# A change to a kernel

A Trainium2 kernel in raw Bass. Each change is traced through the code before it is run; then its result is given, and at the end why.

## The inputs

From the reference program:

~~~python
kernel_name = 'mk_xattn_seq_d2_seqx_r8_557a71'
~~~

The reference program's inputs, by name, type and shape:

~~~text
x: float32 [2, 512, 160]
ctx_2048: float32 [2, 154, 256]
fside_S_0: float32 [512]
L0_xattn_W_q: float32 [160, 160]
L0_xattn_W_k: float32 [256, 160]
L0_xattn_W_v: float32 [256, 160]
L0_xattn_W_k_ip: float32 [256, 160]
L0_xattn_W_v_ip: float32 [256, 160]
L0_xattn_W_out: float32 [160, 160]
L0_xattn_b_out: float32 [160]
L1_xattn_a1_wq: float32 [160, 1280]
L1_xattn_a1_wk: float32 [160, 1280]
L1_xattn_a1_wv: float32 [160, 1280]
L1_xattn_a1_wo: float32 [1280, 160]
L1_xattn_a1_bo: float32 [160]
L1_xattn_a2_wq: float32 [160, 1280]
L1_xattn_a2_wk: float32 [256, 1280]
L1_xattn_a2_wv: float32 [256, 1280]
L1_xattn_a2_wo: float32 [1280, 160]
L1_xattn_a2_bo: float32 [160]
L1_xattn_ff_w1: float32 [160, 1280]
L1_xattn_ff_b1: float32 [1280]
L1_xattn_ff_w2: float32 [640, 160]
L1_xattn_ff_b2: float32 [160]
L1_xattn_ln1_g: float32 [160]
L1_xattn_ln1_b: float32 [160]
L1_xattn_ln2_g: float32 [160]
L1_xattn_ln2_b: float32 [160]
L1_xattn_ln3_g: float32 [160]
L1_xattn_ln3_b: float32 [160]
~~~

## The kernel

This version passes the check below. Parts that the changes do not touch are left out, as marked.

~~~python
import concourse.bass as bass
from concourse import mybir
from contextlib import ExitStack
B, S, C = 2, 512, 160
T, E = 154, 256
NIP = 4
TT = T - NIP
HEADS = 20
P = 128
QT = S // P
NT = B * QT
N = B * S
CT = C - P
# ... lines 14 to 17 left out
PAIRS = HEADS // 2
G4 = HEADS // 4
FF = 4 * C
FCH = FF // P
# ... lines 22 to 29 left out
EPS_LN = 1e-5
TINY = 1e-30
SEM_SCALE = 0.5
def cross_attention_block_kernel(nc, A, out):
# ... lines 34 to 38 left out
    with ExitStack() as stack:
# ... lines 40 to 48 left out
        ident = sb("ident", [P, P])
        X = sb("X", [P, NT, C])
        nTm, nTt = sb("nTm", [P, N]), sb("nTt", [3 * CT, N])
        var, root = sb("var", [P, NT]), sb("root", [P, NT])
        bn6, mv, rstd = sb("bn6", [P, NT, 6]), sb("mv", [P, NT, 2]), sb("rstd", [P, NT])
        gcol = sb("gcol", [P, 12])
        scrap = sb("scrap", [P, 1])
# ... lines 56 to 104 left out
        XN = sb("XN", [P, NT, C + 2 * CT])
        nTh, nTl, nT3 = sb("nTh", [P, N], F32R), sb("nTl", [P, N], F32R), sb("nT3", [3 * CT, N], F32R)
# ... lines 107 to 143 left out
        by_act, by_dve = sem("by_act"), sem("by_dve")
        hi_ready = sem("hi_ready")
        dve_step = sem("dve_step")
# ... lines 147 to 149 left out
        square_ready, root_ready = sem("square_ready"), sem("root_ready")
# ... lines 151 to 167 left out
        def make(pe, name):
            k = index[name]
            if 8 <= k < index["n1_m0"]:
                taken(pe, USES[k - 8][0])
            return bank_of(name)
        def taken(eng, name):
            eng.wait_ge(by_act if USES[index[name]][1] == "act" else by_dve, count[name])
        def made(eng, name):
            eng.wait_ge(ps_ready, index[name] + 1)
            return bank_of(name)
# ... lines 178 to 182 left out
        xn_ready, xn3_ready, bias_added = sem("xn_ready"), sem("xn3_ready"), sem("bias_added")
        nh_ready, nl_ready = sem("nh_ready"), sem("nl_ready")
        names = ("raw", "rawo", "w", "wv", "wo", "s", "m", "p", "pt", "t", "ph", "pd", "pv", "rden", "rsp", "o",
                 "kh", "kc", "qh", "vh", "misc6", "misc7", "taken6", "taken7")
        at = [{n: sem(f"{n}_{kind}") for n in names} for kind in ("self", "cross")]
# ... lines 188 to 223 left out
        def finish(a, kind, ins):
            ins.then_inc(at[a][f"misc{ {n: bk for n, _, bk in MISC[a]}[kind] }"], 1)
# ... lines 226 to 229 left out
        def take(a, kind, ins):
            ins.then_inc(at[a][f"taken{ {n: bk for n, _, bk in MISC[a]}[kind] }"], 1)
        def gone(eng, a, i, v, kind):
            bk, n = shared(a, i, v, kind)
            reach(eng, at[a][f"taken{bk}"], n)
# ... lines 235 to 237 left out
        def _(sp):
# ... lines 239 to 249 left out
            for k in range(3):
                for j, v in enumerate(("g", "b")):
                    col = A[f"L1_xattn_ln{k + 1}_{v}"].rearrange("(c a) -> c a", a=1)
                    sp.dma_start(gcol[:, 4 * k + j:4 * k + j + 1], col[0:P, :]).then_inc(loaded_small, 16)
# ... lines 254 to 285 left out
            sp.wait_ge(xn_ready, 2 * B)
            ff1 = A["L1_xattn_ff_w1"]
            sp.dma_start(f1raw[:, :], ff1[0:P, :]).then_inc(ff_raw, 16)
            for k in range(3):
                sp.dma_start(f1rawt[k * CT:(k + 1) * CT, :], ff1[P:C, :]).then_inc(ff_raw, 16)
# ... lines 291 to 293 left out
            rows = out.rearrange("b (t p) c -> p (b t) c", p=P)
            for k, t in enumerate(range(0, NT, 3)):
                n = min(3, NT - t)
                sp.wait_ge(x_final, k + 1)
                sp.dma_start(rows[:, t:t + n, :], X[:, t:t + n, :]).then_inc(stored, 16)
            sp.wait_ge(stored, 16 * 3)
        @block.gpsimd
        def _(pool):
            steps = 0
# ... lines 303 to 307 left out
            def link(ins):
                nonlocal steps
                steps += 1
                ins.then_inc(pool_step, 1)
                pool.wait_ge(pool_step, steps)
# ... lines 313 to 321 left out
            pool.wait_ge(pool_step, steps)
# ... lines 323 to 328 left out
            for c in range(EC):
                pool.tensor_copy(ipR[:, c, :, :, :], cT[:, c, :, TT:T].rearrange("p b (h n) -> p b h n", h=1)
                                 .broadcast_to([P, B, HEADS, NIP])).then_inc(ip_ready, 1)
            for c in range(EC):
                for b in range(B):
                    pool.tensor_copy(cT4[:, c, b, :, 0:TTAIL],
                                     cT[:, c, b, P:T].rearrange("p (j n) -> p j n", j=1)
                                     .broadcast_to([P, 4, TTAIL])).then_inc(ip_ready, 1)
            def split_weights(names, q, before):
                for n in names:
                    pool.tensor_copy(wh[n][:, :], raw[n][:, :]).then_inc(q["w"], 1)
                    pool.tensor_copy(w3[n][:, :], rawt[n][0:3 * CT, :]).then_inc(q["w"], 1)
# ... lines 341 to 359 left out
            def queries0(i, n):
                if inside(i, 0, 1, QT):
# ... lines 362 to 366 left out
                    pool.tensor_copy(qs0[:, b, g, :], QT0[:, g, bass.ds(i * P + b * S, P)]).then_inc(q0_ready, 1)
# ... lines 368 to 396 left out
            pool.tensor_tensor(X[:, :, :], X[:, :, :], brow[:, 0:1, :].broadcast_to([P, NT, C]), ALU.add)\
                .then_inc(bias_added, 1)
# ... lines 399 to 403 left out
            def after_norm(k):
                pool.wait_ge(xn_ready, B * (k + 1))
                pool.tensor_tensor(X[:, :, :], X[:, :, :], brow[:, k + 1:k + 2, :].broadcast_to([P, NT, C]),
                                   ALU.add).then_inc(bias_added, 1)
            def spread(a, i, b):
# ... lines 409 to 415 left out
                pool.tensor_copy(rsp[:, :, :, :], rden[:, b, :, :].rearrange("p t (h o) -> p t h o", o=1)
                                 .broadcast_to([P, QT, 2, D1])).then_inc(q["rsp"], 1)
# ... lines 418 to 434 left out
            def value_weights2(i):
                if inside(i, 0, 1, PAIRS):
# ... lines 437 to 440 left out
                    for c, src in enumerate((raw, rawt)):
# ... lines 442 to 447 left out
            def ff_weights(i, n):
                if not isinstance(i, int) or i < PAIRS - 1:
# ... lines 450 to 455 left out
                elif n == 2:
                    pool.wait_ge(ff_w, 2)
                    low = slice(0, CT)
                    pool.tensor_tensor(f13[low, :], f1rawt[low, :], f13[low, :].bitcast(F32), ALU.subtract)\
                        .then_inc(ff_w, 1)
                else:
                    pool.tensor_tensor(f1l[:, :], f1raw[:, :], f1h[:, :].bitcast(F32), ALU.subtract)\
# ... lines 463 to 473 left out
                ff_weights(i, 3)
                tails2(i, 4)
                tails2(i, 5)
            bk, n = shared(0, PAIRS - 1, 0, "v")
# ... lines 478 to 486 stand in the diff
        def _(act):
            def copy(out_, in_, **kw):
                return act.activation(out_, in_, ACT.Copy, **kw)
            act.wait_ge(square_ready, 1)
            act.activation(ips[:, 3:4], ips[:, 1:2], ACT.Sqrt).then_inc(root_ready, 1)
            for c in range(EC):
                copy(cT[:, c, :, :], made(act, f"cT{c}")[:, 0:B * T].rearrange("p (b t) -> p b t", b=B))\
# ... lines 494 to 496 left out
            for h in range(B):
                copy(nTm[:, h * S:(h + 1) * S], made(act, f"x_m{h}")).then_inc(by_act, 1)
            for dst, src in [(wke[:, k, c, :, 0:24], wkv0[:, k, c, :]) for k in range(2) for c in range(EC)] + [
                    (wqe[:, :, 0:24], wq0[:, :]), (wqet[:, :, 0:24], wq0t[:, :])]:
                rows = src.shape[0]
                copy(dst.rearrange("p h (r d) -> p h r d", r=3),
                     src.rearrange("p (h r d) -> p h r d", r=1, d=D0)
                     .broadcast_to([rows, HEADS, 3, D0])).then_inc(spread_ready, 1)
            for b in range(B):
                ps = made(act, f"GV_{b}")
                copy(GV[:, b, :, 0:P], ps[:, 0:P].rearrange("p (h t) -> p h t", h=1).broadcast_to([P, HEADS, P]))
                copy(GV[:, b, :, P:TT], ps[:, P:TT].rearrange("p (h t) -> p h t", h=1)
                     .broadcast_to([P, HEADS, TXTAIL]), scale=2.0)
                copy(GV[:, b, :, TT:TT + D0], ps[:, TT:TT + C].rearrange("p (h d) -> p h d", d=D0))
                copy(GV[:, b, :, TT + D0:RHS], ps[:, TT + C:TT + C + NIP].rearrange("p (h n) -> p h n", h=1)
                     .broadcast_to([P, HEADS, NIP])).then_inc(by_act, 1)
            halves = [u[0] for u in USES if u[0][:3] in ("K0_", "Q0_")]
            for n, name in enumerate(halves):
                if n == G4:
                    for b in range(B):
                        ps = made(act, f"VT_{b}")
                        copy(VT0[:, b, :], ps[:, 0:4 * HEADS])
                        copy(VT0t[:, b, :], ps[0:CT, 4 * HEADS:8 * HEADS]).then_inc(by_act, 1)
                    for b in range(B):
                        copy(VW0[:, b, :], made(act, f"VW_{b}")[0:4 * HEADS, 0:C]).then_inc(by_act, 1)
                if n >= 2:
                    taken(act, halves[n - 2])
                cols = B * T if name[0] == "K" else 512
                copy(hi0[:, n % 2, 0:cols], made(act, name)[:, 0:cols],
                     scale=1.0 if name[0] == "K" else D0 ** -0.5).then_inc(hi_ready, 1)
            def exps0(i, k):
# ... lines 528 to 534 left out
                for j in range(4):
                    ins = act.activation(P0[:, k % 5, j, 0:TT],
                                         (bank01, bank23)[k % 2][:, j // 2, j % 2 * T:j % 2 * T + TT],
                                         ACT.Exp, bias=nmax0[:, k % 5, j:j + 1],
                                         accum_out=den0[:, v % B, 4 * g + j:4 * g + j + 1])
                ins.then_inc(p0_ready, 1)
            def evac0(i, k):
# ... lines 542 to 545 left out
                copy(PT0[:, k % 2, :, :], bank45[:, 0, :].rearrange("p (j s) -> p j s", j=4))
                copy(PT0t[:, k % 2, :], bank45[:, 1, 0:P]).then_inc(pt0_ready, 1)
# ... lines 548 to 555 left out
            act.wait_ge(square_ready, 2)
            act.activation(h1[:, :, :], h3[:, :, :], ACT.Sqrt).then_inc(root_ready, 1)
            for b in range(B):
                cols, t = slice(b * S, (b + 1) * S), slice(b * QT, (b + 1) * QT)
                copy(nTm[:, cols], made(act, f"TX_m{b}")).then_inc(by_act, 1)
                copy(nTt[0:CT, cols], made(act, f"TX_t{b}")[0:CT, :]).then_inc(by_act, 1)
                act.wait_ge(f_ready, b + 1)
# ... lines 563 to 586 stand in the diff
                if not isinstance(i, int) or i > 0:
                    arrived(act, a, i, v, "outb")
                copy(wo[:, :], raw["o"][:, :]).then_inc(q["wo"], 1)
            def spread_sums(a, i, v):
                unit = i * B + v + (0 if a == 1 else -1)
# ... lines 592 to 598 stand in the diff
                if not inside(i, v + ahead, B, UNITS):
                    return
                b = (v + ahead) % B
                ps = arrived(act, 0, i, v, kind)
                if kind == "k":
                    copy(kS[0:64, b, 0, :], ps[0:64, :])
                    copy(kS[64:P, b, 1, :], ps[64:P, :]).then_inc(q["kh"], 1)
                elif kind == "q":
                    copy(qS[0:64, b, 0, :], ps[0:64, :], scale=D1 ** -0.5)
                    copy(qS[64:P, b, 1, :], ps[64:P, :], scale=D1 ** -0.5).then_inc(q["qh"], 1)
                else:
# ... lines 610 to 612 left out
                    copy(vH[:, b, 0, :, 0:64], ps[:, :, 0:64])
                    copy(vH[:, b, 1, :, 64:P], ps[:, :, 64:P]).then_inc(q["vh"], 1)
            def copy_keys(i, v, h):
# ... lines 616 to 619 left out
                own, other = (slice(0, 64), slice(64, P)) if h == 0 else (slice(64, P), slice(0, 64))
                copy(kS[other, b, h, :], kS[own, b, h, :]).then_inc(q["kc"], 1)
            def exp1(i, k):
# ... lines 623 to 629 left out
                act.activation(pr[:, k // 4 % 2, k % 4, :], bank[k % 2], ACT.Exp,
                               bias=nmax[:, k // 4 % 2, k % 4:k % 4 + 1],
                               accum_out=den[:, k // 8 % B, k % 4, k // 4 % 2:k // 4 % 2 + 1]).then_inc(q["p"], 1)
            def high_p(i, k):
                reach(act, q["t"], i * 16 + k + 1)
                reach(act, q["pv"], i * 16 + k - 3)
                copy(pH[:, k % 4, :], bank[2 + k % 2]).then_inc(q["ph"], 1)
            def self_attention(i):
                for k in range(16):
# ... lines 639 to 641 left out
                        high1(i, v, STEPS1[step])
                    if step < 2:
                        copy_keys(i, v, step)
                    if step == 2 and v == 1:
                        out_weights(0, i, 0)
# ... lines 647 to 652 stand in the diff
            copy_keys(0, -1, 1)
            exp1(0, 0)
            exp1(0, 1)
            high1(0, -1, "v")
            for k in range(2, 5):
# ... lines 658 to 665 stand in the diff
                    return
                half = k % 2
                reach(act, r["t"], i * 4 + k - 1)
                if half == 0:
                    reach(act, r["rden"], i * B + k // 2 - 1)
                for j in range(2):
                    reach(act, r["m"], i * 8 + 2 * k + j + 1)
                    for h in range(2):
                        ins = act.activation(P2[:, k % 2, 2 * j + h, 0:T], bank[j][:, h * T:(h + 1) * T],
                                             ACT.Exp, bias=nmax2[:, k % 2, 2 * j + h:2 * j + h + 1],
                                             accum_out=den[:, k // 2 % B, 2 * half + j, h:h + 1])
                    ins.then_inc(r["p"], 1)
            def high2(i, v, kind):
# ... lines 679 to 682 left out
                if kind == "k":
                    copy(k2H[0:64, b, 0, :], ps[0:64, 0:T])
                    copy(k2H[64:P, b, 1, :], ps[64:P, 0:T]).then_inc(r["kh"], 1)
                else:
                    copy(q2H[:, b, :], ps, scale=D1 ** -0.5).then_inc(r["qh"], 1)
# ... lines 688 to 693 stand in the diff
                        if k == 1:
                            out_weights(1, i, 0)
# ... lines 696 to 707 stand in the diff
                    reach(act, ff_hid, (c - 2) * B + h + 1)
                    act.activation(gel[:, c % 2, h * S:(h + 1) * S], bank[2 + h], ACT.Gelu,
                                   bias=b1col[:, FCH + c:FCH + c + 1]).then_inc(ff_gel, 1)
        @block.vector
        def _(dve):
            steps = 0
            def link(ins):
                nonlocal steps
                steps += 1
                ins.then_inc(dve_step, 1)
                dve.wait_ge(dve_step, steps)
            link(dve.memset(KB0[:, 0:3, :, :, :].bitcast(F32), 0.0))
            dve.wait_ge(loaded_ctx, 96)
            link(dve.tensor_tensor_reduce(out=ipj[:, :], in0=ipn[:, :], in1=ipn[:, :], scale=1.0, scalar=0.0,
                                          op0=ALU.mult, op1=ALU.add, accum_out=ips[:, 0:1]))
            dve.tensor_scalar(ips[:, 1:2], ips[:, 0:1], TINY, None, ALU.max).then_inc(square_ready, 1)
            dve.wait_ge(root_ready, 1)
            link(dve.tensor_scalar(ips[:, 1:2], ips[:, 3:4], EPS_NORM, None, ALU.max))
            link(dve.reciprocal(ips[:, 2:3], ips[:, 1:2]))
            dve.tensor_scalar(ipj[:, :], ipn[:, :], ips[:, 2:3], None, ALU.mult).then_inc(s_ipn, 1)
            dve.wait_ge(masks_ready, 1)
            heads = ident[:, :].rearrange("p (j r) -> p j r", j=4)
            link(dve.tensor_reduce(low_q[:, :], heads[:, :, 16:24], AX.XY, ALU.add))
            link(dve.tensor_reduce(low_k[:, :], heads[:, :, 8:16], AX.XY, ALU.add))
            dve.tensor_scalar(lows_q[:, :], low_q[:, :], D0 ** -0.5, None, ALU.mult).then_inc(dve_step, 1)
            steps += 1
            link(dve.tensor_scalar(sign_q[:, :], low_q[:, :], -2.0, 1.0, ALU.mult, ALU.add))
            link(dve.tensor_scalar(sign_k[:, :], low_k[:, :], -2.0, 1.0, ALU.mult, ALU.add))
            for h in range(B):
                dve.tensor_copy(nTt[0:CT, h * S:(h + 1) * S], made(dve, f"x_t{h}")[0:CT, :]).then_inc(by_dve, 1)
            dve.tensor_copy(ipT[:, :, :], made(dve, "ipT")[:, 0:EC * B * NIP].rearrange("p (c n) -> p c n", c=EC))\
                .then_inc(by_dve, 1)
            dve.wait_ge(masks_ready, 4)
            for b in range(B):
                ps = made(dve, f"GVt_{b}")
# ... lines 743 to 751 left out
                ins.then_inc(by_dve, 1)
            for b in range(B):
                dve.tensor_tensor(VB0[:, b, :], made(dve, f"VB_{b}")[0:4 * HEADS, 0:C], bmask[:, :], ALU.mult)\
                    .then_inc(by_dve, 1)
            dve.wait_ge(masks_ready, 6)
            for n, (name, _) in enumerate([u for u in USES if u[0][:3] in ("K0_", "Q0_")]):
# ... lines 758 to 760 left out
                if name[0] == "K":
# ... lines 762 to 769 left out
                    ins.then_inc(by_dve, 1)
                else:
# ... lines 772 to 774 left out
                    dve.scalar_tensor_tensor(out=QT0[:, g, h * S:(h + 1) * S], in0=ps, scalar=lows_q[:, 0:1],
                                             in1=tm0[:, n % 2, :], op0=ALU.mult, op1=ALU.add).then_inc(by_dve, 1)
# ... lines 777 to 788 left out
            def norms0(i, k):
                b, g = k // G4, k % G4
                for j in range(4):
# ... lines 792 to 794 left out
                    dve.tensor_tensor_reduce(out=P0[:, k % 5, j, 0:TT], in0=u[:, 0:TT], in1=P0[:, k % 5, j, 0:TT],
                                             scale=1.0, scalar=0.0, op0=ALU.mult, op1=ALU.add,
# ... lines 797 to 813 left out
            dve.tensor_scalar(h3[:, :, :], sq, TINY, None, ALU.max).then_inc(square_ready, 1)
            link(dve.reciprocal(h2[:, :, :], sums))
            batches = [slice(b * QT, (b + 1) * QT) for b in range(B)]
            def wide(t, k, n):
                return t[:, k, :].rearrange("p t (h o) -> p t h o", o=1).broadcast_to([P, QT, HEADS, n])
            for k in batches:
                dve.tensor_tensor(TX[:, k, :, :], text[:, k], wide(h2, k, D0), ALU.mult).then_inc(tx_ready, 1)
            dve.wait_ge(root_ready, 2)
            dve.wait_ge(tx_ready, B)
            link(dve.scalar_tensor_tensor(out=h2[:, :, :], in0=sums, scalar=EPS_NORM, in1=h1[:, :, :],
                                          op0=ALU.mult, op1=ALU.max))
            link(dve.reciprocal(h1[:, :, :], h2[:, :, :]))
            for k in batches:
                link(dve.tensor_tensor(f1[:, k, :, :], dots[:, k], wide(h1, k, NIP), ALU.mult))
                link(dve.scalar_tensor_tensor(out=f2[:, k, :, :], in0=f1[:, k, :, :], scalar=SEM_SCALE,
                                              in1=simg[:, k], op0=ALU.mult, op1=ALU.add))
                link(dve.tensor_reduce(h2[:, k, :], f2[:, k, :, :], AX.X, ALU.max))
                dve.tensor_tensor(f1[:, k, :, :], f2[:, k, :, :], wide(h2, k, NIP), ALU.subtract).then_inc(f_ready, 1)
            dve.wait_ge(loaded_small, 16 * SMALL)
            for b, k in enumerate(batches):
                dve.wait_ge(fe_ready, b + 1)
                link(dve.tensor_reduce(h1[:, k, :], f2[:, k, :, :], AX.X, ALU.add))
                link(dve.reciprocal(h2[:, k, :], h1[:, k, :]))
                link(dve.tensor_tensor(h3[:, k, :], h2[:, k, :], smask[:, :].rearrange("p (t o) -> p t o", o=1)
                                       .broadcast_to([P, QT, HEADS]), ALU.mult))
                dve.tensor_tensor(f1[:, k, :, :], f2[:, k, :, :], wide(h3, k, NIP), ALU.mult).then_inc(fn_ready, 1)
            dve.wait_ge(bias_added, 1)
            for k in range(4):
                dve.tensor_tensor(X[:, 2 * k:2 * k + 2, :], X[:, 2 * k:2 * k + 2, :],
# ... lines 843 to 880 stand in the diff
                    return
                t = (v - 1) % B * QT + 2 * half
                take(a, kind, dve.tensor_tensor(X[:, t:t + 2, :], X[:, t:t + 2, :],
                                                arrived(dve, a, i, v, kind)[:, 0:2 * C]
                                                .rearrange("p (t c) -> p t c", t=2), ALU.add))
            def inverse_sums(a, i, v):
                q = at[a]
                per = 16 if a == 0 else 8
# ... lines 889 to 895 stand in the diff
                ahead = 2 if kind == "k" else 1
                if not inside(i, v + ahead, B, UNITS):
                    return
                b = (v + ahead) % B
                ps = arrived(dve, 0, i, v, kind)
                reach(dve, q[kind + "h"], i * B + v + ahead + 1)
                if kind == "k":
                    dve.wait_ge(zeroed, 1)
                    dve.tensor_tensor(kL[0:64, b, 0, :], ps[0:64, :], kS[0:64, b, 0, :].bitcast(F32), ALU.subtract)
                    ins = dve.tensor_tensor(kL[64:P, b, 1, :], ps[64:P, :], kS[64:P, b, 1, :].bitcast(F32),
                                            ALU.subtract)
                elif kind == "q":
                    dve.scalar_tensor_tensor(out=qS[64:P, b, 0, :], in0=ps[0:64, :], scalar=D1 ** -0.5,
                                             in1=qS[0:64, b, 0, :].bitcast(F32), op0=ALU.mult, op1=ALU.subtract)
                    ins = dve.scalar_tensor_tensor(out=qS[0:64, b, 1, :], in0=ps[64:P, :], scalar=D1 ** -0.5,
                                                   in1=qS[64:P, b, 1, :].bitcast(F32), op0=ALU.mult,
                                                   op1=ALU.subtract)
                else:
                    ps = ps.rearrange("p (k d) -> p k d", k=KC)
                    for h in range(2):
                        c = slice(64 * h, 64 * h + 64)
                        ins = dve.tensor_tensor(vL[:, b, h, :, c], ps[:, :, c], vH[:, b, h, :, c].bitcast(F32),
                                                ALU.subtract)
# ... lines 919 to 925 left out
            def low_p(i, k):
                reach(dve, q["ph"], i * 16 + k + 1)
                dve.tensor_tensor(pL[:, k % 4, :], bank[2 + k % 2], pH[:, k % 4, :].bitcast(F32), ALU.subtract)\
                    .then_inc(q["pd"], 1)
            def scale_out1(i, v):
                if not inside(i, v - 1, B, UNITS):
                    return
                gone(dve, 0, i, v, "sums")
                reach(dve, q["pv"], i * 16 + 8 * v)
                b = (v - 1) % B
                dve.tensor_tensor(oT[:, b, :], bank[4 + b], rbs[:, :], ALU.mult).then_inc(q["o"], 1)
            def self_attention(i):
                for k in range(16):
# ... lines 939 to 941 left out
                    if step in STEPS1:
                        low1(i, v, STEPS1[step])
                    if step == 4:
                        scale_out1(i, v)
# ... lines 946 to 951 stand in the diff
            max1(0, 1)
            low1(0, -1, "v")
            for k in range(2, 5):
# ... lines 955 to 966 stand in the diff
                    return
                for j in range(2):
                    reach(dve, r["s"], i * 8 + 2 * k + j + 1)
                    dve.tensor_reduce(nmax2[:, k % 2, 2 * j:2 * j + 2],
# ... lines 971 to 979 left out
            def values2(i, v):
# ... lines 981 to 987 left out
                for j in range(2):
                    for h in range(2):
                        rows = slice(64 * j + 32 * h, 64 * j + 32 * h + 32)
                        ins = dve.tensor_copy(vZ2t[rows, b, j, 64 * h:64 * h + 64],
                                              ps[rows, P + 64 * h:P + 64 * h + 64])
                take(1, "v", ins)
            def low2(i, v, kind):
# ... lines 995 to 999 left out
                if kind == "k":
                    dve.tensor_tensor(k2L[0:64, b, 0, :], ps[0:64, 0:T], k2H[0:64, b, 0, :].bitcast(F32),
                                      ALU.subtract)
                    ins = dve.tensor_tensor(k2L[64:P, b, 1, :], ps[64:P, 0:T], k2H[64:P, b, 1, :].bitcast(F32),
                                            ALU.subtract)
                else:
                    ins = dve.scalar_tensor_tensor(out=q2L[:, b, :], in0=ps, scalar=D1 ** -0.5,
                                                   in1=q2H[:, b, :].bitcast(F32), op0=ALU.mult, op1=ALU.subtract)
                take(1, kind, ins)
            def scale_out2(i, v):
                gone(dve, 1, i, v, "sums")
                reach(dve, r["pv"], i * 4 + 2 * v + 2)
                dve.tensor_tensor(oT[:, v, :], bank[5], rbs[:, :], ALU.mult).then_inc(r["o"], 1)
            def cross_attention(i):
                for k in range(4):
                    v = k // 2
                    max2(i, k + 2)
                    evac2(i, k + 1)
                    if k % 2 == 0:
                        values2(i, v)
# ... lines 1020 to 1043 stand in the diff
                    reach(dve, ff_a, c * B + h + 1)
                    reach(dve, ff_gel, c * B + h + 1)
                    reach(dve, ff_out, (c - 2) * B + h + 1)
                    cols = slice(h * S, (h + 1) * S)
                    dve.scalar_tensor_tensor(out=hid[:, c % 2, cols], in0=bank[h], scalar=b1col[:, c:c + 1],
                                             in1=gel[:, c % 2, cols], op0=ALU.add, op1=ALU.mult).then_inc(ff_hid, 1)
            for k, t in enumerate(range(0, NT, 3)):
                n = min(3, NT - t)
                reach(dve, ff_out, (FCH - 1) * B + (t + n - 1) // QT + 1)
                dve.tensor_tensor(X[:, t:t + n, :], X[:, t:t + n, :],
                                  bank[4 + k][:, 0:n * C].rearrange("p (t c) -> p t c", t=n), ALU.add)\
                    .then_inc(x_final, 1)
        @block.tensor
        def _(pe):
            def done(ins):
                ins.then_inc(ps_ready, 1)
            pe.wait_ge(masks_ready, 1)
            pe.wait_ge(loaded_ctx, 96)
            for c in range(EC):
                ps = make(pe, f"cT{c}")
                for b in range(B):
                    pe.transpose(ps[:, b * T:b * T + P], cm[:, b, c * P:(c + 1) * P], ident[:, :])
                    ins = pe.transpose(ps[:, b * T + P:(b + 1) * T], ct[:, b, c * P:(c + 1) * P],
                                       ident[0:TTAIL, 0:TTAIL])
                done(ins)
            def turn(src, kind):
                for part, cols in (("m", slice(0, P)), ("t", slice(P, C))):
                    for h in range(B):
                        ps = make(pe, f"{kind}_{part}{h}")
                        for t in range(QT):
                            ins = pe.transpose(ps[0:cols.stop - cols.start, t * P:(t + 1) * P],
                                               src[:, h * QT + t, cols], ident[:, :])
                        done(ins)
# ... lines 1077 to 1125 left out
            for b in range(B):
                cols = slice(b * S, (b + 1) * S)
# ... lines 1128 to 1144 left out
            def turn0(i, k):
# ... lines 1146 to 1152 left out
                pe.transpose(bank45[:, 1, 0:P], P0t[:, k % 2, :, :], ident[:, :]).then_inc(t0_ready, 1)
# ... lines 1154 to 1175 left out
            for b in range(B):
                pe.wait_ge(tx_ready, b + 1)
                for part, lo, hi in (("m", 0, P), ("t", P, C)):
                    ps = make(pe, f"TX_{part}{b}")
                    for t in range(QT):
                        tx = TX[:, b * QT + t, :, :].rearrange("p h d -> p (h d)")
                        ins = pe.transpose(ps[0:hi - lo, t * P:(t + 1) * P], tx[:, lo:hi], ident[:, :])
                    done(ins)
            outs = []
            for k in range(4):
                ps = make(pe, f"out_{k}")
                outs.append(ps)
                taken(pe, f"TX_t{k // 2}")
                for j in range(2):
                    t, o = slice((2 * k + j) * P, (2 * k + j + 1) * P), ps[:, j * C:(j + 1) * C]
                    pe.matmul(o, nTm[:, t], wo0[:, :], start=(j == 0), stop=False, skip_group_check=True)
                    pe.matmul(o, nTt[0:CT, t], wo0t[:, :], start=False, stop=False, skip_group_check=True)
            for b in range(B):
                pe.wait_ge(fn_ready, b + 1)
                ps = make(pe, f"F_{b}")
                for t in range(QT):
                    ins = pe.transpose(ps[0:4 * HEADS, t * P:(t + 1) * P],
                                       f1[:, b * QT + t, :, :].rearrange("p h n -> p (h n)"), ident[:, :])
                done(ins)
            for k in range(4):
                taken(pe, f"F_{k // 2}")
                for j in range(2):
                    t = slice((2 * k + j) * P, (2 * k + j + 1) * P)
# ... lines 1204 to 1219 stand in the diff
            def by_weights(ps, high, low, third, cols):
                pe.matmul(ps, high, nTh[:, cols], start=True, stop=False)
                pe.matmul(ps, low, nTh[:, cols], start=False, stop=False)
                pe.matmul(ps, high, nTl[:, cols], start=False, stop=False)
                return pe.matmul(ps, third, nT3[:, cols], start=False, stop=True)
            def spread_sums(a, i, v):
                ps = use(pe, a, i, v, "sums")
                reach(pe, at[a]["rsp"], i * B + v + (0 if a == 0 else 1))
                for t in range(QT):
                    ins = pe.transpose(ps[:, t * P:(t + 1) * P], rsp[:, t, :, :], ident[:, :])
                finish(a, "sums", ins)
            def project(a, i, v, half):
                if not inside(i, v - 1, B, UNITS):
                    return
                kind, b = ("outa", "outb")[half], (v - 1) % B
                ps = use(pe, a, i, v, kind)
                reach(pe, at[a]["o"], i * B + v)
                if v == 1:
                    reach(pe, at[a]["wo"], i + 1)
                for j in range(2):
                    t = 2 * half + j
# ... lines 1241 to 1247 stand in the diff
                if not inside(i, v + ahead, B, UNITS):
                    return
                b = (v + ahead) % B
                if kind == "k" and b == 0:
                    reach(pe, q["w"], (i + (v + 2) // 2) * 12 + 12)
                ps = use(pe, 0, i, v, kind)
                if kind != "v":
                    ins = by_weights(ps, wh[kind][:, :], wl[kind][:, :], w3[kind][:, :], slice(b * S, (b + 1) * S))
                else:
                    for k in range(KC):
                        o, cols = ps[:, k * P:(k + 1) * P], slice(b * S + k * P, b * S + (k + 1) * P)
                        pe.matmul(o, nTh[:, cols], wh["v"][:, :], start=(k == 0), stop=False, skip_group_check=True)
                        pe.matmul(o, nTh[:, cols], wl["v"][:, :], start=False, stop=False, skip_group_check=True)
                        pe.matmul(o, nTl[:, cols], wh["v"][:, :], start=False, stop=False, skip_group_check=True)
                        ins = pe.matmul(o, nT3[:, cols], w3["v"][:, :], start=False, stop=True,
                                        skip_group_check=True)
                finish(0, kind, ins)
            def scores1(i, k):
# ... lines 1266 to 1268 left out
                if k % 8 == 0:
                    v = k // 8
                    gone(pe, 0, i, v - 2, "k")
                    gone(pe, 0, i, v - 1, "q")
# ... lines 1273 to 1278 left out
            def turn1(i, k):
# ... lines 1280 to 1282 left out
                for t in range(QT):
                    ins = pe.transpose(bank[2 + k % 2][:, t * P:(t + 1) * P],
                                       pr[:, k // 4 % 2, t, k % 4 * P:(k % 4 + 1) * P], ident[:, :])
                ins.then_inc(q["t"], 1)
            def mix1(i, k):
# ... lines 1288 to 1290 left out
                if k % 8 == 0:
                    reach(pe, q["o"], i * B + k // 8 - 1)
                    gone(pe, 0, i, k // 8 - 1, "v")
# ... lines 1294 to 1313 left out
            turned(1, 1)
            scores1(0, 0)
            scores1(0, 1)
            inputs1(0, -1, "v")
            for k in range(2, 5):
                scores1(0, k)
# ... lines 1320 to 1330 stand in the diff
                    return
                b = v % B
                if kind == "k" and b == 0:
                    reach(pe, r["w"], (i + (v + 2) // 2) * 6 + 6)
# ... lines 1335 to 1338 left out
                else:
                    ins = by_weights(ps, wh["q"][:, :], wl["q"][:, :], w3["q"][:, :], slice(b * S, (b + 1) * S))
# ... lines 1341 to 1354 left out
            def scores2(i, k):
# ... lines 1356 to 1358 left out
                if half == 0:
                    gone(pe, 1, i, k // 2 - 2, "k")
                    gone(pe, 1, i, k // 2 - 2, "q")
                for j in range(2):
                    reach(pe, r["p"], i * 8 + 2 * k + j - 1)
                    o, t = bank[j][:, 0:2 * T], 2 * half + j
                    cols = slice(t * P, (t + 1) * P)
                    pe.matmul(o, q2H[:, b, cols], k2H[:, b, :, :], start=True, stop=False)
                    pe.matmul(o, q2H[:, b, cols], k2L[:, b, :, :], start=False, stop=False)
                    pe.matmul(o, q2L[:, b, cols], k2H[:, b, :, :], start=False, stop=True).then_inc(r["s"], 1)
# ... lines 1369 to 1378 left out
            def turn_tails2(i, k):
# ... lines 1380 to 1383 left out
                pe.transpose(bank[4][:, 0:P], P2t[:, k % 2, :, :], ident[:, :]).then_inc(r["t"], 1)
            def mix2(i, k):
                b, half = k // 2, k % 2
                if half == 0:
                    reach(pe, r["o"], i * B + b)
                    gone(pe, 1, i, b - 1, "v")
# ... lines 1390 to 1398 left out
            def cross_attention(i):
                for k in range(4):
# ... lines 1401 to 1409 left out
                    else:
                        keys_queries2(i, v, "k")
                        turn_tails2(i, k + 1)
                        keys_queries2(i, v, "q")
                        mix2(i, k)
# ... lines 1415 to 1420 stand in the diff
            keys_queries2(0, -1, "k")
            keys_queries2(0, -1, "q")
            scores2(0, 1)
# ... lines 1424 to 1432 stand in the diff
                for h in range(B):
                    reach(pe, free, (c - 1) * B + h + 1)
                    w_ = slice(s * FF + c * P, s * FF + (c + 1) * P)
                    by_weights(bank[2 * s + h], f1h[:, w_], f1l[:, w_], f13[:, w_], slice(h * S, (h + 1) * S))\
                        .then_inc(made_sem, 1)
            def ff_back(c):
                for t in range(NT):
# ... lines 1440 to 1454 left out
def kernel(**inputs):
# ... lines 1456 to 1465 left out
    result = nc.dram_tensor("result", (B, S, C), _mybir.dt.float32, kind="ExternalOutput").ap()
# ... lines 1467 to 1469 left out
~~~

## The check

Each version is built for the chip and then run in the instruction-level simulator with its race detector on. The run must end, and the outputs must be finite and agree with the reference within bounds. A version can fail by a data race, a semaphore race, a deadlock, NaN or inf, wrong values, a read of memory that it has not written, or a refusal by the build. The simulator fills memory that was never written with NaN and refuses most reads of bytes that still belong to an earlier tile. The race detector takes semaphore waits and drains, with what follows from them, as order. Queue order serves between TensorE's matmuls and transposes, except in the row-tile case below; on another engine it does not order a compute instruction's write after an earlier compute instruction's read, whatever the distance. It also counts as data races, when nothing orders them, two engines on one PSUM bank and 32-partition quadrant, reads included; two matmuls from different row tiles of one tiling mode into one bank and quadrant; and two Pool instructions in which different Q7 cores both read or both write the same 16 partitions, the cores being counted from each operand's start partition. A wait on an engine's compute instruction covers its earlier compute instructions. Most reads of SBUF or PSUM bytes last written under another tensor's name are refused, padding included.

## Change 1, to the kernel above

~~~diff
--- before.py
+++ after.py
@@ -478,9 +478,9 @@
             hold(q[f"misc{bk}"], n)
             weights2(0)
             value_weights2(0)
-            after_norm(1)
             tails2(0, 0)
             tails2(0, 1)
+            after_norm(1)
             sweep(pool, PAIRS, cross_attention)
             after_norm(2)
         @block.scalar
@@ -563,24 +563,24 @@
                 act.activation(f2[:, t, :, :], f1[:, t, :, :], ACT.Exp).then_inc(fe_ready, 1)
             for b in range(B):
                 copy(FT[:, b * S:(b + 1) * S], made(act, f"F_{b}")[0:4 * HEADS, :]).then_inc(by_act, 1)
-            def norm_out(n):
-                act.wait_ge(square_ready, n + 2)
-                act.activation(root[:, :], var[:, :], ACT.Sqrt).then_inc(root_ready, 1)
-                act.activation(scrap[:, :], ident[:, 0:1], ACT.Exp if n < 3 else ACT.Gelu)
-                for b in range(B):
-                    act.wait_ge(xn_ready, B * (n - 1) + b + 1)
-                    t = slice(b * QT, (b + 1) * QT)
-                    copy(XN[:, t, C:C + 2 * CT].rearrange("p t (r c) -> p t r c", r=2),
-                         XN[:, t, P:C].rearrange("p t (r c) -> p t r c", r=1).broadcast_to([P, QT, 2, CT]))\
-                        .then_inc(xn3_ready, 1)
+            def norm_root(n, b):
+                act.wait_ge(square_ready, 2 + B * (n - 1) + b + 1)
+                k = slice(b * QT, (b + 1) * QT)
+                act.activation(root[:, k], var[:, k], ACT.Sqrt).then_inc(root_ready, 1)
+                if b == B - 1:
+                    act.activation(scrap[:, :], ident[:, 0:1], ACT.Exp if n < 3 else ACT.Gelu)
+            def norm_high(n, b):
+                act.wait_ge(xn_ready, B * (n - 1) + b + 1)
+                t, cols = slice(b * QT, (b + 1) * QT), slice(b * S, (b + 1) * S)
+                copy(XN[:, t, C:C + 2 * CT].rearrange("p t (r c) -> p t r c", r=2),
+                     XN[:, t, P:C].rearrange("p t (r c) -> p t r c", r=1).broadcast_to([P, QT, 2, CT]))\
+                    .then_inc(xn3_ready, 1)
                 if n == 1:
                     act.wait_ge(loaded_small, 16 * SMALL)
-                for b in range(B):
-                    cols = slice(b * S, (b + 1) * S)
-                    for part, high, rows, c in (("m", nTh, P, 4 * n - 4), ("t", nT3, 3 * CT, 4 * n - 2)):
-                        act.activation(high[0:rows, cols], made(act, f"n{n}_{part}{b}")[0:rows, :], ACT.Identity,
-                                       scale=gcol[0:rows, c:c + 1], bias=gcol[0:rows, c + 1:c + 2])\
-                            .then_inc(nh_ready, 1)
+                for part, high, rows, c in (("m", nTh, P, 4 * n - 4), ("t", nT3, 3 * CT, 4 * n - 2)):
+                    act.activation(high[0:rows, cols], made(act, f"n{n}_{part}{b}")[0:rows, :], ACT.Identity,
+                                   scale=gcol[0:rows, c:c + 1], bias=gcol[0:rows, c + 1:c + 2])\
+                        .then_inc(nh_ready, 1)
             def out_weights(a, i, v):
                 q = at[a]
                 reach(act, q["rawo"], i * 16 + 16)
@@ -592,7 +592,10 @@
                 ps = arrived(act, a, i, v, "sums")
                 reach(act, at[a]["o"], unit)
                 take(a, "sums", copy(rbs[:, :], ps))
-            norm_out(1)
+            for b in range(B):
+                norm_root(1, b)
+            for b in range(B):
+                norm_high(1, b)
             q = at[0]
             def high1(i, v, kind):
                 ahead = 2 if kind == "k" else 1
@@ -647,6 +650,8 @@
                     if step == 3 and inside(i, v - 1, B, UNITS):
                         spread_sums(0, i, v)
                     exp1(i, k + 5)
+                    if k == 14 and isinstance(i, int) and i == PAIRS - 1:
+                        norm_root(2, 0)
             high1(0, -2, "k")
             high1(0, -1, "q")
             copy_keys(0, -1, 0)
@@ -658,8 +663,9 @@
                 exp1(0, k)
             high1(0, -1, "k")
             sweep(act, PAIRS, self_attention)
+            norm_high(2, 0)
             spread_sums(0, PAIRS, 0)
-            norm_out(2)
+            norm_root(2, 1)
             r = at[1]
             def exps2(i, k):
                 if not inside(i, k, 4, 4 * PAIRS):
@@ -688,6 +694,8 @@
             def cross_attention(i):
                 for k in range(4):
                     exps2(i, k + 2)
+                    if k == 2 and isinstance(i, int) and i == PAIRS - 1:
+                        norm_root(3, 0)
                     if k % 2:
                         high2(i, k // 2, "k")
                         high2(i, k // 2, "q")
@@ -696,12 +704,15 @@
                         spread_sums(1, i, k // 2)
             high2(0, -2, "k")
             high2(0, -2, "q")
+            norm_high(2, 1)
             exps2(0, 0)
             high2(0, -1, "k")
             high2(0, -1, "q")
             exps2(0, 1)
             sweep(act, PAIRS, cross_attention)
-            norm_out(3)
+            norm_high(3, 0)
+            norm_root(3, 1)
+            norm_high(3, 1)
             for c in range(FCH):
                 for h in range(B):
                     reach(act, ff_g, c * B + h + 1)
@@ -843,38 +854,37 @@
                                   made(dve, f"out_{k}")[:, 0:2 * C].rearrange("p (t c) -> p t c", t=2), ALU.add)\
                     .then_inc(by_dve, 1)
             taken(dve, "out_3")
-            norms = 0
-            def norm():
-                nonlocal steps, norms
-                for t in range(NT):
+            def norm_rows(n, b):
+                nonlocal steps
+                tiles = range(b * QT, (b + 1) * QT)
+                k = slice(b * QT, (b + 1) * QT)
+                for t in tiles:
                     dve.bn_stats(bn6[:, t, :], X[:, t, :]).then_inc(dve_step, 1)
-                for t in range(NT):
-                    dve.wait_ge(dve_step, steps + t + 1)
+                for m, t in enumerate(tiles):
+                    dve.wait_ge(dve_step, steps + m + 1)
                     dve.bn_aggr(mv[:, t, :], bn6[:, t, :]).then_inc(dve_step, 1)
-                steps += 2 * NT
+                steps += 2 * QT
                 dve.wait_ge(dve_step, steps)
-                dve.tensor_scalar(var[:, :], mv[:, :, 1], EPS_LN, None, ALU.add).then_inc(square_ready, 1)
-                norms += 1
-                dve.wait_ge(root_ready, 2 + norms)
-                link(dve.reciprocal(rstd[:, :], root[:, :]))
-                for t in range(NT):
+                dve.tensor_scalar(var[:, k], mv[:, k, 1], EPS_LN, None, ALU.add).then_inc(square_ready, 1)
+                dve.wait_ge(root_ready, 2 + B * (n - 1) + b + 1)
+                link(dve.reciprocal(rstd[:, k], root[:, k]))
+                for t in tiles:
                     ins = dve.tensor_scalar(XN[:, t, 0:C], X[:, t, :], mv[:, t, 0:1], rstd[:, t:t + 1],
                                             ALU.subtract, ALU.mult)
-                    if t % QT == QT - 1:
-                        ins.then_inc(xn_ready, 1)
+                ins.then_inc(xn_ready, 1)
+            def norm_split(n, b):
                 low = slice(2 * CT, 3 * CT)
-                for b in range(B):
-                    cols = slice(b * S, (b + 1) * S)
-                    for m, (part, full, high, dst, rows) in enumerate((("m", nTm, nTh, nTl, slice(0, P)),
-                                                                       ("t", nTt, nT3, nT3, low))):
-                        ps = made(dve, f"n{norms}_{part}{b}")
-                        c = 4 * norms - 4 + 2 * m
-                        dve.wait_ge(nh_ready, 4 * (norms - 1) + 2 * b + m + 1)
-                        dve.tensor_scalar(full[rows, cols], ps[rows, :], gcol[rows, c:c + 1],
-                                          gcol[rows, c + 1:c + 2], ALU.mult, ALU.add).then_inc(by_dve, 1)
-                        taken(dve, f"n{norms}_{part}{b}")
-                        dve.tensor_tensor(dst[rows, cols], full[rows, cols], high[rows, cols].bitcast(F32),
-                                          ALU.subtract).then_inc(nl_ready, 1)
+                cols = slice(b * S, (b + 1) * S)
+                for m, (part, full, high, dst, rows) in enumerate((("m", nTm, nTh, nTl, slice(0, P)),
+                                                                   ("t", nTt, nT3, nT3, low))):
+                    ps = made(dve, f"n{n}_{part}{b}")
+                    c = 4 * n - 4 + 2 * m
+                    dve.wait_ge(nh_ready, 4 * (n - 1) + 2 * b + m + 1)
+                    dve.tensor_scalar(full[rows, cols], ps[rows, :], gcol[rows, c:c + 1],
+                                      gcol[rows, c + 1:c + 2], ALU.mult, ALU.add).then_inc(by_dve, 1)
+                    taken(dve, f"n{n}_{part}{b}")
+                    dve.tensor_tensor(dst[rows, cols], full[rows, cols], high[rows, cols].bitcast(F32),
+                                      ALU.subtract).then_inc(nl_ready, 1)
             def add_out(a, i, v, half):
                 kind = ("outa", "outb")[half]
                 if not inside(i, v - 1, B, UNITS):
@@ -889,7 +899,10 @@
                 reach(dve, q["p"], i * per + per // 2 * (v + 1))
                 reach(dve, q["rsp"], i * B + v - 1)
                 dve.reciprocal(rden[:, v, :, :], den[:, v, :, :]).then_inc(q["rden"], 1)
-            norm()
+            for b in range(B):
+                norm_rows(1, b)
+            for b in range(B):
+                norm_split(1, b)
             dve.wait_ge(bias_added, 2)
             q = at[0]
             def low1(i, v, kind):
@@ -946,6 +959,10 @@
                         inverse_sums(0, i, v)
                     if step in (5, 6):
                         add_out(0, i, v, step - 5)
+                    if k == 14 and isinstance(i, int) and i == PAIRS - 1:
+                        for kind in ("outa", "outb"):
+                            gone(dve, 0, i, 1, kind)
+                        norm_rows(2, 0)
             low1(0, -2, "k")
             low1(0, -1, "q")
             max1(0, 0)
@@ -955,12 +972,13 @@
                 max1(0, k)
             low1(0, -1, "k")
             sweep(dve, PAIRS, self_attention)
+            norm_split(2, 0)
             scale_out1(PAIRS, 0)
             add_out(0, PAIRS, 0, 0)
             add_out(0, PAIRS, 0, 1)
+            gone(dve, 0, PAIRS, 0, "outa")
             gone(dve, 0, PAIRS, 0, "outb")
-            norm()
-            dve.wait_ge(bias_added, 3)
+            norm_rows(2, 1)
             r = at[1]
             def max2(i, k):
                 if not inside(i, k, 4, 4 * PAIRS):
@@ -1020,24 +1038,32 @@
                         inverse_sums(1, i, v)
                         add_out(1, i, v, 0)
                         add_out(1, i, v, 1)
+                        if k == 2 and isinstance(i, int) and i == PAIRS - 1:
+                            for kind in ("outa", "outb"):
+                                gone(dve, 1, i, 1, kind)
+                            norm_rows(3, 0)
                     else:
                         low2(i, v, "k")
                         low2(i, v, "q")
                         scale_out2(i, v)
             low2(0, -2, "k")
             low2(0, -2, "q")
+            norm_split(2, 1)
             values2(0, -1)
             max2(0, 0)
             low2(0, -1, "k")
             low2(0, -1, "q")
             max2(0, 1)
             evac2(0, 0)
+            dve.wait_ge(bias_added, 3)
             sweep(dve, PAIRS, cross_attention)
+            norm_split(3, 0)
             add_out(1, PAIRS, 0, 0)
             add_out(1, PAIRS, 0, 1)
             gone(dve, 1, PAIRS, 0, "outb")
             gone(dve, 1, PAIRS, 0, "outa")
-            norm()
+            norm_rows(3, 1)
+            norm_split(3, 1)
             dve.wait_ge(bias_added, 4)
             for c in range(FCH):
                 for h in range(B):
@@ -1204,16 +1230,14 @@
                     ins = pe.matmul(outs[k][:, j * C:(j + 1) * C], FT[:, t], VW0[:, k // 2, :], start=False,
                                     stop=True, skip_group_check=True)
                 done(ins)
-            def turn_norm(n):
-                for b in range(B):
-                    for part, cols in (("m", slice(0, P)), ("t", slice(P, C + 2 * CT))):
-                        ps = make(pe, f"n{n}_{part}{b}")
-                        pe.wait_ge(xn_ready if part == "m" else xn3_ready, B * (n - 1) + b + 1)
-                        for t in range(QT):
-                            ins = pe.transpose(ps[0:cols.stop - cols.start, t * P:(t + 1) * P],
-                                               XN[:, b * QT + t, cols], ident[:, :])
-                        done(ins)
-                turned(n, 0)
+            def turn_norm(n, b):
+                for part, cols in (("m", slice(0, P)), ("t", slice(P, C + 2 * CT))):
+                    ps = make(pe, f"n{n}_{part}{b}")
+                    pe.wait_ge(xn_ready if part == "m" else xn3_ready, B * (n - 1) + b + 1)
+                    for t in range(QT):
+                        ins = pe.transpose(ps[0:cols.stop - cols.start, t * P:(t + 1) * P],
+                                           XN[:, b * QT + t, cols], ident[:, :])
+                    done(ins)
             def turned(n, b):
                 taken(pe, f"n{n}_t{b}")
                 pe.wait_ge(nl_ready, 4 * (n - 1) + 2 * (b + 1))
@@ -1241,7 +1265,9 @@
                     ins = pe.matmul(ps[:, j * C:(j + 1) * C], oT[:, b, t * P:(t + 1) * P], wo[:, :],
                                     start=True, stop=True)
                 finish(a, kind, ins)
-            turn_norm(1)
+            for b in range(B):
+                turn_norm(1, b)
+            turned(1, 0)
             q = at[0]
             def inputs1(i, v, kind):
                 ahead = 2 if kind == "k" else 1
@@ -1320,11 +1346,14 @@
             inputs1(0, -1, "k")
             sweep(pe, PAIRS, self_attention)
             mix1(PAIRS - 1, 14)
+            turn_norm(2, 0)
             mix1(PAIRS - 1, 15)
             spread_sums(0, PAIRS, 0)
             project(0, PAIRS, 0, 0)
             project(0, PAIRS, 0, 1)
-            turn_norm(2)
+            gone(pe, 0, PAIRS, 0, "outa")
+            gone(pe, 0, PAIRS, 0, "outb")
+            turned(2, 0)
             r = at[1]
             def keys_queries2(i, v, kind):
                 if not inside(i, v + 2, B, UNITS):
@@ -1415,6 +1444,7 @@
                         spread_sums(1, i, v)
             keys_queries2(0, -2, "k")
             keys_queries2(0, -2, "q")
+            turn_norm(2, 1)
             turned(2, 1)
             values2(0, -1)
             scores2(0, 0)
@@ -1424,9 +1454,10 @@
             turn2(0, 0)
             turn_tails2(0, 0)
             sweep(pe, PAIRS, cross_attention)
+            turn_norm(3, 0)
             project(1, PAIRS, 0, 0)
             project(1, PAIRS, 0, 1)
-            turn_norm(3)
+            turn_norm(3, 1)
             turned(3, 1)
             pe.wait_ge(ff_w, 4)
             def ff_in(c, s, made_sem, free):
~~~

### Trace

1. The hunks in order.
- Pool: `after_norm(1)` moves behind `tails2(0, 0)` and `tails2(0, 1)`. It touches X, `xn_ready`, `bias_added`.
- ACT: `norm_out(n)` becomes `norm_root(n, b)` (var, root, scrap, `square_ready`, `root_ready`) and `norm_high(n, b)` (XN tail, nTh, nT3, `xn3_ready`, `nh_ready`).
- ACT calls: root(2,0) at k == 14 of the last self pair, high(2,0) after that sweep, root(2,1) after `spread_sums`, high(2,1) inside the cross prologue, root(3,0) at k == 2 of the last cross pair, the rest after it.
- DVE: `norm()` becomes `norm_rows(n, b)` and `norm_split(n, b)`, placed likewise, with added `gone` waits. `bias_added` 3 is awaited later.
- PE: `turn_norm(n, b)` is per batch. (2,0) sits between `mix1(PAIRS - 1, 14)` and `mix1(PAIRS - 1, 15)`, (3,0) before the last projects. `gone` waits and `turned(2, 0)` are added; `turned(3, 0)` goes.

2. Do the semaphore counts agree? `square_ready` starts with 1 (ips) and 2 (h3). Then `norm_rows` gives 3,4 / 5,6 / 7,8. ACT waits `2 + B * (n - 1) + b + 1`: 3 for (1,0), 5 for (2,0), 8 for (3,1). `root_ready` runs the same way and DVE waits the same numbers. `xn_ready` and `xn3_ready` rise to 6; the waits `B * (n - 1) + b + 1` match. `nh_ready` is 4 a norm, with DVE waiting 1..12. `nl_ready` is 12 at the end and `turned(3,1)` asks 4*2+4 = 12. One engine alone increments each, in order. The counts agree.

3. `dve_step`: four bn_stats, four bn_aggr, `steps += 2 * QT` = 8. Waits `steps + m + 1` for m = 0..3 cover each bn_stats. `link` on the reciprocal adds one. `nonlocal steps` is declared. Good.

4. Is X of batch 0 final at `norm_rows(2, 0)`? `t = (v - 1) % B * QT + 2 * half`, so v = 1 is batch 0. In pair 9, k = 13 and k = 14 (steps 5, 6) do outa and outb. `norm_rows` stands after both, and `gone` on both kinds waits for their `take` increments. Batch 1's last add is `add_out(0, PAIRS, 0, ...)`, followed by both `gone` and `norm_rows(2, 1)`. In cross, `add_out(1, 9, 1, ...)` at k = 2 precedes `norm_rows(3, 0)`. Each read is ordered by a semaphore, not by queue position.

5. Can DVE at k = 14 and ACT block each other? DVE waits `root_ready` 5; ACT reaches `norm_root(2, 0)` at its own k = 14. High-part copies need turns through index 14 and `reach(act, q["pv"], i * 16 + k - 3)` = 155, which is mix index 10. PE needs `pd` of index 10, long since given by DVE. `exp1(9, 19)` lies past the end. ACT arrives, meets `square_ready` 5 and replies.

6. PE after that sweep: `turn_norm(2, 0)` waits `xn_ready` 3 (DVE k = 14) and `xn3_ready` 3, from ACT after its k = 15. That asks `pv` 156, mix index 11, already issued. So `mix1(9, 15)` is not needed first. DVE does its k = 15 work, then `norm_split(2, 0)`, served by PE's transposes and ACT's `nh_ready` 5, 6. `scale_out1(PAIRS, 0)` then needs `pv` 160, from `mix1(9, 15)` behind `turn_norm`. ACT does `spread_sums` before `norm_root(2, 1)`, and DVE reaches `norm_rows(2, 1)` after the projects. No cycle.

7. Cross prologue: PE runs keys and queries (-2), then `turn_norm(2, 1)`; ACT runs high2 (-2), then `norm_high(2, 1)`; DVE runs low2 (-2), then `norm_split(2, 1)`. The queues match. `keys_queries2(0, -2, "q")` uses batch 0, covered by `turned(2, 0)`: `nl_ready` 6. Batch 1 comes after `turned(2, 1)`.

8. Pool: does moving `after_norm(1)` starve DVE? `tails2(0, 1)` should need `exps2(0, 1)`, hence `max2(0, 1)`, which DVE issues before `dve.wait_ge(bias_added, 3)`. The body of `tails2` is left out; nothing printed makes it wait on the cross sweep. DVE's operations before that wait leave X alone. `after_norm(1)` waits `xn_ready` 4, after every read of X by `norm_rows(2, *)`.

9. Last cross pair: ACT `norm_root(3, 0)` at k = 2 waits `square_ready` 7. Before that DVE needs `inverse_sums(1, 9, 1)`, 80 `p` increments; `exps2(9, 3)` was issued at ACT k = 1. The project needs `wo` from ACT k = 1 and `o` 19 from `scale_out2(9, 0)` at DVE k = 1. All precede. DVE k = 3 and PE's later sums follow. After the sweep the order high(3,0), project, rows(3,1), root(3,1), high(3,1) matches on all three engines.

10. Write-after-read on mv, rstd, var, XN: DVE rewrites batch 0 in (2,0) after `norm_split(1, 0)` waited on `nh_ready`, which ACT gives after waiting on `xn_ready` of (1,0); that covers the old reads. ACT's XN copy and PE's transposes of norm 1 are covered by `made` and `nh_ready`. nTh and nT3 of batch 0 are rewritten in `norm_high(2, 0)`; their last projections, for pair 9, were consumed earlier by ACT and DVE. Slices of var, root and rstd are separate by batch, and every slice is written before it is read.

11. PSUM banks of `n2_m0` and `n2_t0`: `make` skips `taken` for indices from `n1_m0` on, so safety rests on what `bank_of` returns, and its lines are left out. Printed self-attention uses banks 0, 1 for scores, 2, 3 for turns, 4, 5 for outputs, and `misc6`, `misc7`. At `turn_norm(2, 0)` banks 0 and 1 are idle: every exp is over by ACT k = 10. Bank 7 would meet `spread_sums(0, PAIRS, 0)`, whose waits do not name the readers of the norm banks, and bank 3 would meet the low-part read of index 15. The Trainium skill's PSUM page makes two engines in one bank and quadrant a collision. A plain modulo count could land there; a separate mapping of `n2_m0` and `n2_t0` onto 0 and 1 would not. The special case in `make` hints at a separate mapping but does not prove it. No printed line shows a clash.

12. At (3,0), before the last projects, banks 0 to 3 are drained: `norm_rows(3, 0)` follows `evac2(9, 3)`, and its `xn_ready` orders PE behind it. `turned(3, 1)` covers batch 0 too, since `nl_ready` is DVE's alone. The removed `turned(3, 0)` loses nothing printed.

13. The misc banks pass from `at[0]` to `at[1]`: PE's `gone(pe, 0, PAIRS, 0, "outa")` and `"outb"` close that. The sums reader is covered by `o` 20 in `project`.

14. Weighing: counts and X ordering close on printed lines, and queue order as far as it is printed. The riskiest new access is the write of `n2_m0` and `n2_t0` amid the self-attention tail; `pe.wait_ge(xn_ready if part == "m" else xn3_ready, ...)` orders it after the earlier readers of idle banks, but `bank_of` is not visible. The forecast is a pass, with a PSUM bank race as the main alternative.

Verdict before the run: it passes the check (chance of passing: 66 in 100).

### Result

The version passed the check.

## Why change 1 passed

A near version failed with a data race:

~~~text
RaceCondition: Single-core race (core 0)
READ(X) without proper synchronization with prior op WRITE(X) which is DVE instruction #1142, but this READ is only synchronized with DVE instructions through #1139.
Prior Instruction I-3231 : DVE TensorTensor wait:S[misc6_self]>=59 out=[dt.float32@X_set:[[1280, 128], [1, 320]]] in=[dt.float32@X_set:[[1280, 128], [1, 320]], dt.float32@bank67_set:[[1024, 128], [1, 320]]] op=AluOpType.add  update:S[taken6_self]++1
Current Instruction I-3236 : DVE BNStats out=[dt.float32@bn6_set:[[48, 128], [1, 6]]] in=[dt.float32@X_set:[[1280, 128], [1, 160]]]  update:S[dve_step]++1
~~~

From that version to this one:

~~~diff
--- before.py
+++ after.py
@@ -961,4 +961,6 @@
                         add_out(0, i, v, step - 5)
                     if k == 14 and isinstance(i, int) and i == PAIRS - 1:
+                        for kind in ("outa", "outb"):
+                            gone(dve, 0, i, 1, kind)
                         norm_rows(2, 0)
             low1(0, -2, "k")
@@ -975,4 +977,5 @@
             add_out(0, PAIRS, 0, 0)
             add_out(0, PAIRS, 0, 1)
+            gone(dve, 0, PAIRS, 0, "outa")
             gone(dve, 0, PAIRS, 0, "outb")
             norm_rows(2, 1)
@@ -1037,4 +1040,6 @@
                         add_out(1, i, v, 1)
                         if k == 2 and isinstance(i, int) and i == PAIRS - 1:
+                            for kind in ("outa", "outb"):
+                                gone(dve, 1, i, 1, kind)
                             norm_rows(3, 0)
                     else:
@@ -1045,5 +1050,4 @@
             low2(0, -2, "q")
             norm_split(2, 1)
-            dve.wait_ge(bias_added, 3)
             values2(0, -1)
             max2(0, 0)
@@ -1052,4 +1056,5 @@
             max2(0, 1)
             evac2(0, 0)
+            dve.wait_ge(bias_added, 3)
             sweep(dve, PAIRS, cross_attention)
             norm_split(3, 0)
~~~

The easiest place to break is DVE's own read of X. In the last self pair, at k == 13 and k == 14, `add_out` writes X tiles 0–1 and 2–3. `norm_rows(2, 0)` then runs `dve.bn_stats(bn6[:, t, :], X[:, t, :])` on those same tiles, on the same engine. Queue order does not make that read safe. The message treats it as a race, and the skill's Vector page says the DRAIN does not make a same-engine read-after-write safe.

`gone(dve, 0, i, 1, kind)` for both kinds waits on the `taken` counts that `add_out` raises through `take`, so the sums have landed.

The near version lacked that loop. Its BNStats (I-3236) read X while ordered only through DVE #1139, and the TensorTensor add I-3231 (#1142, raising `taken6_self`) was not covered. The semaphore name places the writer in self-attention. It is the add at k == 13: both patterns of X in the message start at the beginning of X, and that add writes tiles 0–1. The matching loop `gone(dve, 1, i, 1, kind)` before `norm_rows(3, 0)` closes the same hazard in cross-attention; its absence alone was not run.

The earlier kernel was protected because `norm()` followed `gone(dve, 0, PAIRS, 0, "outb")`, and a wait on a later DVE instruction covers earlier ones.

On a chip. No chip run of this version is shown, and a pass in the simulator leaves that open.

The trace in hindsight. The forecast was right. Step 4 decided it: it put the last adds to batch 0 at k = 13 and 14 and closed the read of X by the `gone` waits, "not by queue position". That is exactly what the near version lacked. Step 11 rested on the left-out `bank_of`, and step 8 on the left-out body of `tails2`; step 14 therefore ranked the PSUM banks as the riskiest access. The pass settles both doubts for the simulator: no bank clash and no stall between Pool and DVE was found. The recounted values hold, among them `square_ready` 5, 7 and 8, `pv` 155, 156 and 160, and `nl_ready` 12.

To carry over. When a normalization is moved up to directly follow the vector adds that produce its input, check for a semaphore wait on those adds between them, since the same engine's queue order does not cover a read after a write.
